# A change to a kernel

A Trainium2 kernel in Tile for eight cores. Each change is traced through the code before it is run; then its result is given, and at the end why.

## The inputs

From the reference program:

~~~python
kernel_name = 'mk_xattn_ffn_d1_seqx_r4_bd3beb'
~~~

The reference program's inputs, by name, type and shape, before any split over the cores:

~~~text
x: bfloat16 [2, 512, 256]
ctx_1024: bfloat16 [2, 1024, 256]
L0_xattn_Wq: bfloat16 [16, 256, 16]
L0_xattn_bq: bfloat16 [16, 16]
L0_xattn_Wk: bfloat16 [16, 256, 16]
L0_xattn_bk: bfloat16 [16, 16]
L0_xattn_Wv: bfloat16 [16, 256, 16]
L0_xattn_bv: bfloat16 [16, 16]
L0_xattn_Wo: bfloat16 [256, 256]
L0_xattn_bo: bfloat16 [256]
L0_ffn_router_w: bfloat16 [8, 256]
L0_ffn_w_fc: bfloat16 [8, 256, 1024]
L0_ffn_b_fc: bfloat16 [8, 1024]
L0_ffn_w_proj: bfloat16 [8, 1024, 256]
L0_ffn_b_proj: bfloat16 [8, 256]
~~~

## The kernel

This version passes the check below.

~~~python
import numpy as np
from concourse import mybir
import concourse.bass as bass
BF = mybir.dt.bfloat16
F32 = mybir.dt.float32
ALU = mybir.AluOpType
AF = mybir.ActivationFunctionType
AX = mybir.AxisListType
P = 128
HT = 64
def input_shard_spec():
    return {
        "x": ("core_a", ("core_b", "hbm"), None),
        "ctx_1024": ("core_a", None, None),
    }
def kernel(tc, ins, outs):
    nc = tc.nc
    out = outs[0]
    x_in = ins["x"][0]
    ctx_in = ins["ctx_1024"][0]
    cp = tc.alloc_tile_pool(name="const", bufs=1)
    wp = tc.alloc_tile_pool(name="wts", bufs=1)
    wk = tc.alloc_tile_pool(name="work", bufs=1)
    ep = tc.alloc_tile_pool(name="exps", bufs=6)
    psS = tc.alloc_tile_pool(name="psS", bufs=2, space=bass.MemoryType.PSUM)
    psM = tc.alloc_tile_pool(name="psM", bufs=3, space=bass.MemoryType.PSUM)
    psA = tc.alloc_tile_pool(name="psA", bufs=1, space=bass.MemoryType.PSUM)
    x_sb = wk.tile([P, 256], BF, name="x_sb")
    x_h = wk.tile([HT, 2, 256], BF, name="x_h")
    ctx_sb = wk.tile([P, 8, 256], BF, name="ctx_sb")
    wqr = wp.tile([P, 2, 8, 2, 16], BF, name="wqr")
    wkr = wp.tile([P, 2, 8, 2, 16], BF, name="wkr")
    wq = wp.tile([P, 2, 2, 8, 16], BF, name="wq")
    wkk = wp.tile([P, 2, 2, 8, 16], BF, name="wkk")
    wv = wp.tile([P, 16, 2, 16], BF, name="wv")
    wo = wp.tile([P, 2, 256], BF, name="wo")
    br1 = wp.tile([6, P], BF, name="br1")
    br2 = wp.tile([64, P], BF, name="br2")
    bo = wp.tile([1, 256], BF, name="bo")
    rw = wp.tile([8, 256], BF, name="rw")
    bp = wp.tile([1, 8, 256], BF, name="bp")
    wfc = [wp.tile([P, 2, 1024], BF, name=f"wfc{e}") for e in range(8)]
    wpr = [wp.tile([P, 8, 256], BF, name=f"wpr{e}") for e in range(8)]
    ones1 = cp.tile([1, P], BF, name="ones1")
    mhalf = cp.tile([P, 1], F32, name="mhalf")
    identf = cp.tile([P, P], F32, name="identf")
    identb = cp.tile([P, P], BF, name="identb")
    zz = cp.tile([P, 512], BF, name="zz")
    pmask = cp.tile([P, 2], F32, name="pmask")
    v_sb = wk.tile([P, 8, 16, 17], BF, name="v_sb")
    with tc.manual_schedule():
        ctx_v = ctx_in.rearrange("(p t) c -> p t c", p=P)
        wq_v = ins["L0_xattn_Wq"].rearrange("h (p j) d -> p h (j d)", j=2)
        wk_v = ins["L0_xattn_Wk"].rearrange("h (p j) d -> p h (j d)", j=2)
        wo_v = ins["L0_xattn_Wo"].rearrange("(r q d) c -> q r d c", q=2, d=16)
        nc.sync.dma_start(out=x_sb[:], in_=x_in)
        nc.scalar.dma_start(out=wkr[:, 0], in_=wk_v[:, 0:8])
        nc.sync.dma_start(out=ctx_sb[:, 0:4, :], in_=ctx_v[:, 0:4, :])
        nc.scalar.dma_start(out=wqr[:, 0], in_=wq_v[:, 0:8])
        nc.gpsimd.dma_start(out=br1[0:2, :], in_=ins["L0_xattn_bq"].rearrange("(g h) d -> g (h d)", g=2))
        nc.gpsimd.dma_start(out=br1[2:4, :], in_=ins["L0_xattn_bk"].rearrange("(g h) d -> g (h d)", g=2))
        nc.gpsimd.dma_start(out=br1[4:6, :].rearrange("q (r d) -> q r d", d=16),
                            in_=ins["L0_xattn_bv"].rearrange("(r q) d -> q r d", q=2))
        nc.sync.dma_start(out=ctx_sb[:, 4:8, :], in_=ctx_v[:, 4:8, :])
        nc.scalar.dma_start(out=wkr[:, 1], in_=wk_v[:, 8:16])
        nc.sync.dma_start(out=wv[:], in_=ins["L0_xattn_Wv"].rearrange("h (p j) d -> p h (j d)", j=2))
        nc.sync.dma_start(out=wqr[:, 1], in_=wq_v[:, 8:16])
        def load_fc(e):
            nc.sync.dma_start(out=wfc[e][:], in_=ins["L0_ffn_w_fc"][e].rearrange("(p j) h -> p j h", j=2))
        load_fc(0)
        for q in range(2):
            nc.sync.dma_start(out=wo[:, q, :], in_=wo_v[q])
        nc.sync.dma_start(out=br2[:], in_=ins["L0_ffn_b_fc"].rearrange("e (k p) -> (e k) p", p=P))
        nc.sync.dma_start(out=x_h[:], in_=x_in.rearrange("(f p) c -> p f c", f=2))
        nc.sync.dma_start(out=bo[:], in_=ins["L0_xattn_bo"].rearrange("(o c) -> o c", o=1))
        nc.sync.dma_start(out=rw[:], in_=ins["L0_ffn_router_w"][:, :])
        nc.sync.dma_start(out=bp[:], in_=ins["L0_ffn_b_proj"].rearrange("(o e) c -> o e c", o=1))
        for e in range(1, 8):
            load_fc(e)
        for e in range(8):
            nc.sync.dma_start(out=wpr[e][:], in_=ins["L0_ffn_w_proj"][e].rearrange("(k p) c -> p k c", p=P))
        nc.gpsimd.memset(identf[:], 0.0)
        nc.gpsimd.affine_select(out=identf[:], in_=identf[:], compare_op=ALU.not_equal, fill=1.0, base=0,
                                pattern=[[-1, P]], channel_multiplier=1)
        nc.gpsimd.memset(mhalf[:], -0.5)
        nc.vector.memset(zz[:], 0.0)
        nc.vector.memset(ones1[:], 1.0)
        nc.vector.tensor_copy(identb[:], identf[:])
        nc.vector.tensor_reduce(pmask[:], identf[:].rearrange("p (r q d) -> p q r d", q=2, d=16), axis=AX.XY, op=ALU.add)
        def stats(src, n, name):
            st = wk.tile([n, 6], F32, name=f"st_{name}")
            mv = wk.tile([n, 2], F32, name=f"mv_{name}")
            rs = wk.tile([n, 1], F32, name=f"rs_{name}")
            ve = wk.tile([n, 1], F32, name=f"ve_{name}")
            nc.vector.bn_stats(st[:], src)
            nc.vector.bn_aggr(mv[:], st[:])
            nc.vector.tensor_scalar(ve[:], mv[:, 1:2], 1e-5, None, ALU.add)
            nc.gpsimd.tensor_tensor(rs[:], ve[:], mhalf[0:n, :], ALU.pow)
            return mv, rs
        mv1, rs1 = stats(x_sb[:], P, "a")
        nc.gpsimd.tensor_copy(wq[:, 0].rearrange("p j h d -> p h j d"), wqr[:, 0])
        nc.gpsimd.tensor_copy(wkk[:, 0].rearrange("p j h d -> p h j d"), wkr[:, 0])
        nc.gpsimd.memset(v_sb[:, :, :, 16:17], 1.0)
        nc.gpsimd.tensor_copy(wkk[:, 1].rearrange("p j h d -> p h j d"), wkr[:, 1])
        nc.gpsimd.tensor_copy(wq[:, 1].rearrange("p j h d -> p h j d"), wqr[:, 1])
        ctxT = wk.tile([P, 2, 8, P], BF, name="ctxT")
        kT = wk.tile([P, 2, 8, P], BF, name="kT")
        qm = wk.tile([P, 2, 2, 2, HT], BF, name="qm")
        xn = wk.tile([P, 256], BF, name="xn")
        xnT = wk.tile([P, 2, P], BF, name="xnT")
        bcol1 = wp.tile([P, 6], F32, name="bcol1")
        def ctx_transpose(hf, on_act):
            tpc = psM.tile([P, 2, 4, P], BF, name=f"tpc{hf}", tag="m")
            for j in range(2):
                for t in range(4):
                    nc.tensor.transpose(tpc[:, j, t, :], ctx_sb[:, hf * 4 + t, j::2], identb[:])
            nc.vector.tensor_copy(ctxT[:, 0, hf * 4:hf * 4 + 4, :], tpc[:, 0])
            if on_act:
                nc.scalar.copy(ctxT[:, 1, hf * 4:hf * 4 + 4, :], tpc[:, 1])
            else:
                nc.vector.tensor_copy(ctxT[:, 1, hf * 4:hf * 4 + 4, :], tpc[:, 1])
        def k_proj(g, hf, on_act):
            kp = psM.tile([P, 4, P], F32, name=f"kp{g}{hf}", tag="m")
            for j in range(2):
                nc.tensor.matmul(kp[:], lhsT=wkk[:, g, j], rhs=ctxT[:, j, hf * 4:hf * 4 + 4, :],
                                 start=(j == 0), stop=(j == 1))
            dst = kT[:, g, hf * 4:hf * 4 + 4, :]
            if on_act:
                nc.scalar.activation(dst, kp[:], AF.Identity, bias=bcol1[:, 2 + g:3 + g])
            else:
                nc.vector.tensor_scalar(dst, kp[:], bcol1[:, 2 + g:3 + g], None, ALU.add)
        def v_proj(t2):
            vp = psM.tile([P, 2, 256], F32, name=f"vp{t2}", tag="m")
            for t in range(2):
                for j in range(2):
                    nc.tensor.matmul(vp[:, t, :], lhsT=ctxT[:, j, t2 * 2 + t, :], rhs=wv[:, :, j, :],
                                     start=(j == 0), stop=(j == 1))
            nc.vector.tensor_copy(v_sb[:, t2 * 2:t2 * 2 + 2, :, 0:16], vp[:].rearrange("p t (h d) -> p t h d", h=16))
        def q_proj(g):
            qp = psM.tile([P, P], F32, name=f"qp{g}", tag="m")
            for j in range(2):
                nc.tensor.matmul(qp[:], lhsT=wq[:, g, j], rhs=xnT[:, j, :], start=(j == 0), stop=(j == 1))
            for par in range(2):
                nc.vector.tensor_scalar(qm[:, g, :, par, :], qp[:].rearrange("p (f s) -> p f s", f=2),
                                        bcol1[:, g:g + 1], pmask[:, par:par + 1], ALU.add, ALU.mult)
        units = [(hf, g, t4, rp) for hf in range(2) for g in range(2) for t4 in range(2) for rp in range(2)]
        sps, ess = {}, {}
        avs = {}
        def S(u):
            hf, g, t4, rp = units[u]
            sp = psS.tile([P, 2, 4, 2 * HT], F32, name=f"sp{u}", tag="s")
            sps[u] = sp
            for b in range(4):
                for r in range(2):
                    i = rp * 2 + r
                    nc.tensor.matmul(sp[:, r, b, :], lhsT=kT[32 * i:32 * i + 32, g, t4 * 4 + b, :],
                                     rhs=qm[32 * i:32 * i + 32, g, hf, :, :], start=True, stop=True)
        def X(u):
            es = ep.tile([P, 2, 4, 2 * HT], BF, name=f"es{u}", tag="es")
            ess[u] = es
            nc.scalar.activation(es[:], sps[u][:], AF.Exp, scale=0.25)
        def AV(u):
            hf, g, t4, rp = units[u]
            first = u % 8 == 0
            if first:
                avs[hf] = psA.tile([P, 8, 34], F32, name=f"av{hf}", tag="av")
            av = avs[hf]
            for r in range(2):
                pr = g * 4 + rp * 2 + r
                for b in range(4):
                    t = t4 * 4 + b
                    nc.tensor.matmul(av[:, pr, :], lhsT=ess[u][:, r, b, :],
                                     rhs=v_sb[:, t, 2 * pr:2 * pr + 2, :],
                                     start=(first and r == 0 and b == 0), stop=(u % 8 == 7 and r == 1 and b == 3),
                                     skip_group_check=True)
        def warm(n):
            w = psA.tile([P, 512], F32, name="warm", tag="av")
            for _ in range(n):
                nc.tensor.matmul(w[:], lhsT=zz[:, 0:P], rhs=zz[:], start=True, stop=True)
        warm(6)
        ctx_transpose(0, True)
        tpb = psM.tile([P, 6], BF, name="tpb", tag="m")
        nc.tensor.transpose(tpb[:], br1[:], identb[0:6, 0:6])
        nc.vector.tensor_scalar(xn[:], x_sb[:], mv1[:, 0:1], rs1[:], ALU.subtract, ALU.mult)
        nc.vector.tensor_copy(bcol1[:], tpb[:])
        tpx = psM.tile([P, 2, P], BF, name="tpx1", tag="m")
        for j in range(2):
            nc.tensor.transpose(tpx[:, j, :], xn[:, j::2], identb[:])
        nc.vector.tensor_copy(xnT[:], tpx[:])
        k_proj(0, 0, True)
        q_proj(0)
        S(0)
        S(1)
        ctx_transpose(1, False)
        k_proj(0, 1, False)
        X(0)
        S(2)
        k_proj(1, 0, False)
        q_proj(1)
        X(1)
        S(3)
        v_proj(0)
        v_proj(1)
        X(2)
        S(4)
        AV(0)
        AV(1)
        v_proj(2)
        v_proj(3)
        X(3)
        S(5)
        AV(2)
        k_proj(1, 1, False)
        AV(3)
        bcol2 = wp.tile([P, 64], F32, name="bcol2")
        rwT = wp.tile([P, 2, 8], F32, name="rwT")
        bvb = wp.tile([P, 2, HT], BF, name="bvb")
        xres = wk.tile([HT, 2, 256], F32, name="xres")
        acc = [wk.tile([P, 256], F32, name=f"acc{hf}") for hf in range(2)]
        fin = wk.tile([P, 256], BF, name="fin")
        def side_a():
            tp = psM.tile([P, 64], BF, name="tpb2", tag="m")
            nc.tensor.transpose(tp[:], br2[:], identb[0:64, 0:64])
            nc.vector.tensor_copy(bcol2[:], tp[:])
            tpr = psM.tile([P, 2, 8], BF, name="tpr", tag="m")
            for j in range(2):
                nc.tensor.transpose(tpr[:, j, :], rw[:, j::2], identb[0:8, 0:8])
            nc.vector.tensor_copy(rwT[:], tpr[:])
            for hf in range(2):
                nc.gpsimd.memset(acc[hf][HT:P, :], 0.0)
        def side_b():
            nc.vector.tensor_copy(bvb[:], bcol1[:, 4:6].unsqueeze(2).to_broadcast([P, 2, HT]))
            bvo = psM.tile([HT, 256], F32, name="bvo", tag="m")
            nc.tensor.matmul(bvo[:], lhsT=ones1[:, 0:HT], rhs=bo[:], start=True, stop=False)
            for q in range(2):
                nc.tensor.matmul(bvo[:], lhsT=bvb[:, q, :], rhs=wo[:, q, :], start=False, stop=(q == 1))
            for hf in range(2):
                nc.vector.tensor_tensor(xres[:, hf, :], bvo[:], x_h[:, hf, :], ALU.add)
        xbT = [wk.tile([P, 2, HT], BF, name=f"xbT{hf}") for hf in range(2)]
        csel = [wk.tile([P, 4], F32, name=f"csel{hf}") for hf in range(2)]
        def chain(hf):
            st = {}
            def c1():
                av = avs[hf]
                rden = wk.tile([P, 8], F32, name=f"rden{hf}")
                at = wk.tile([P, 8, 16], F32, name=f"at{hf}")
                for par in range(2):
                    sl = slice(par * HT, par * HT + HT)
                    o = par * 17
                    nc.vector.reciprocal(rden[sl, :], av[sl, :, o + 16])
                    nc.vector.tensor_tensor(at[sl], av[sl, :, o:o + 16],
                                            rden[sl, :].unsqueeze(2).to_broadcast([HT, 8, 16]), ALU.mult)
                st["at"] = at
            def c2():
                tpa = psM.tile([P, P], F32, name=f"tpa{hf}", tag="m")
                nc.tensor.transpose(tpa[:], st["at"][:], identf[:])
                hi = wk.tile([P, 2, HT], BF, name=f"ahi{hf}")
                lo = wk.tile([P, 2, HT], BF, name=f"alo{hf}")
                nc.vector.tensor_copy(hi[:], tpa[:].rearrange("p (q s) -> p q s", q=2))
                nc.vector.tensor_tensor(lo[:], tpa[:].rearrange("p (q s) -> p q s", q=2), hi[:], ALU.subtract)
                st["hl"] = (hi, lo)
            def c3():
                op = psM.tile([HT, 256], F32, name=f"op{hf}", tag="m")
                k = 0
                for a in st["hl"]:
                    for q in range(2):
                        nc.tensor.matmul(op[:], lhsT=a[:, q, :], rhs=wo[:, q, :], start=(k == 0), stop=(k == 3))
                        k += 1
                nc.vector.tensor_tensor(acc[hf][0:HT, :], op[:], xres[:, hf, :], ALU.add)
                mv, rs = stats(acc[hf][0:HT, :], HT, f"b{hf}")
                st["mv"], st["rs"] = mv, rs
            def c4():
                xb = wk.tile([HT, 256], BF, name=f"xb{hf}")
                xf = wk.tile([HT, 256], F32, name=f"xf{hf}")
                nc.vector.tensor_scalar(xb[:], acc[hf][0:HT, :], st["mv"][:, 0:1], st["rs"][:], ALU.subtract, ALU.mult)
                nc.vector.tensor_scalar(xf[:], acc[hf][0:HT, :], st["mv"][:, 0:1], st["rs"][:], ALU.subtract, ALU.mult)
                tp = psM.tile([P, 2, HT], BF, name=f"tpxb{hf}", tag="m")
                for j in range(2):
                    nc.tensor.transpose(tp[:, j, :], xb[:, j::2], identb[0:HT, 0:HT])
                nc.vector.tensor_copy(xbT[hf][:], tp[:])
                st["xf"] = xf
            def c5():
                tp = psM.tile([P, 2, HT], F32, name=f"tpxf{hf}", tag="m")
                for j in range(2):
                    nc.tensor.transpose(tp[:, j, :], st["xf"][:, j::2], identf[0:HT, 0:HT])
                xfT = wk.tile([P, 2, HT], F32, name=f"xfT{hf}")
                nc.vector.tensor_copy(xfT[:], tp[:])
                st["xfT"] = xfT
            def c6():
                lg = psM.tile([P, 8], F32, name=f"lg{hf}", tag="m")
                for q in range(2):
                    for j in range(2):
                        nc.tensor.matmul(lg[q * HT:q * HT + HT, :], lhsT=st["xfT"][:, j, :], rhs=rwT[:, j, :],
                                         start=(j == 0), stop=(j == 1))
                l_sb = wk.tile([P, 8], F32, name=f"l_sb{hf}")
                m8 = wk.tile([P, 8], F32, name=f"m8{hf}")
                sm = wk.tile([P, 1], F32, name=f"sm{hf}")
                th = wk.tile([P, 8], F32, name=f"th{hf}")
                mk = wk.tile([P, 8], F32, name=f"mk{hf}")
                nc.vector.tensor_copy(l_sb[:], lg[:])
                nc.vector.max(m8[:], l_sb[:])
                nc.vector.tensor_scalar(sm[:], m8[:, 0:1], m8[:, 1:2], -0.5, ALU.add, ALU.mult)
                nc.scalar.activation(th[:], l_sb[:], AF.Tanh, bias=sm[:])
                nc.vector.tensor_scalar(mk[:], l_sb[:], m8[:, 1:2], 0.5, ALU.is_ge, ALU.mult)
                for q in range(2):
                    sl = slice(q * HT, q * HT + HT)
                    nc.vector.scalar_tensor_tensor(csel[hf][sl, :], th[sl, q::2], 1.0, mk[sl, q::2], ALU.add, ALU.mult)
            return [c1, c2, c3, c4, c5, c6]
        gls = {}
        hbs = {}
        def fc_mm(dst, hf, e):
            for k in range(8):
                for j in range(2):
                    nc.tensor.matmul(dst[:, k, :], lhsT=wfc[e][:, j, k * P:(k + 1) * P],
                                     rhs=xbT[hf][:, j, :], start=(j == 0), stop=(j == 1))
        def hb_of(hf, pr):
            if (hf, pr) not in hbs:
                hbs[hf, pr] = ep.tile([P, 16, HT], BF, name=f"hb{hf}{pr}", tag="hb")
            return hbs[hf, pr]
        def fc1(hf, e):
            pr = e // 2
            hp = psM.tile([P, 8, HT], F32, name=f"hq{hf}{e}", tag="m")
            fc_mm(hp, hf, e)
            nc.vector.tensor_tensor(hb_of(hf, pr)[:, (e % 2) * 8:(e % 2) * 8 + 8, :], hp[:],
                                    bcol2[:, e * 8:e * 8 + 8].unsqueeze(2).to_broadcast([P, 8, HT]), ALU.add)
        def fc(hf, pr):
            hp = psS.tile([P, 16, HT], F32, name=f"hp{hf}{pr}", tag="s")
            for e in range(2):
                fc_mm(hp[:, e * 8:e * 8 + 8, :], hf, 2 * pr + e)
            nc.vector.tensor_tensor(hb_of(hf, pr)[:], hp[:],
                                    bcol2[:, pr * 16:pr * 16 + 16].unsqueeze(2).to_broadcast([P, 16, HT]), ALU.add)
        def gelu(hf, pr):
            gl = ep.tile([P, 16, HT], BF, name=f"gl{hf}{pr}", tag="gl")
            nc.scalar.activation(gl[:], hbs[hf, pr][:], AF.Gelu_apprx_tanh)
            gls[hf, pr] = gl
        def proj(hf, pr):
            yp = psM.tile([P, 256], F32, name=f"yp{hf}{pr}", tag="m")
            gl = gls[hf, pr]
            for q in range(2):
                nc.tensor.matmul(yp[q * HT:q * HT + HT, :], lhsT=ones1[:, 0:HT], rhs=bp[:, 2 * pr + q, :],
                                 start=True, stop=False, skip_group_check=True)
            for k in range(8):
                for q in range(2):
                    nc.tensor.matmul(yp[q * HT:q * HT + HT, :], lhsT=gl[:, q * 8 + k, :], rhs=wpr[2 * pr + q][:, k, :],
                                     start=False, stop=(k == 7), skip_group_check=True)
            nc.vector.scalar_tensor_tensor(acc[hf][:], yp[:], csel[hf][:, pr:pr + 1], acc[hf][:], ALU.mult, ALU.add)
        def finish(hf):
            nc.vector.tensor_tensor(fin[hf * HT:hf * HT + HT, :], acc[hf][0:HT, :], acc[hf][HT:P, :], ALU.add)
        cA = chain(0)
        cB = chain(1)
        hooks = {4: [side_a], 5: [side_b], 8: [cA[0], cA[1]], 9: [cA[2]], 11: [cA[3]], 12: [cA[4], lambda: fc1(0, 0)],
                 13: [cA[5], lambda: fc1(0, 1)], 14: [lambda: fc1(0, 2)], 15: [lambda: fc1(0, 3)]}
        for u in range(4, 16):
            X(u)
            if u + 2 < 16:
                S(u + 2)
            AV(u)
            for f in hooks.get(u, ()):
                f()
        cB[0]()
        gelu(0, 0)
        gelu(0, 1)
        fc(0, 2)
        cB[1]()
        fc(0, 3)
        cB[2]()
        proj(0, 0)
        gelu(0, 2)
        cB[3]()
        gelu(0, 3)
        proj(0, 1)
        cB[4]()
        fc(1, 0)
        cB[5]()
        gelu(1, 0)
        fc(1, 1)
        gelu(1, 1)
        proj(0, 2)
        fc(1, 2)
        gelu(1, 2)
        proj(0, 3)
        finish(0)
        fc(1, 3)
        gelu(1, 3)
        for pr in range(4):
            proj(1, pr)
        finish(1)
    every = wk.tile([P, 8, 256], BF, name="every")
    with tc.collective(replica_groups=[list(range(8))], shared_outs=[every[:]], sems=1) as cc:
        (recv,) = cc.sems
        cc.remote_dma_broadcast_einops(every[:], fin[:], remote_sem=recv, repeat="R p f -> S p R f")
        cc.wait_inc(recv, 16, acquire=[every[:]])
    out_v = out[:, :, :].flatten_outer_dims().rearrange("(r p) c -> p r c", p=P)
    nc.sync.dma_start(out=out_v, in_=every[:])
    for p in (psA, psM, psS, ep, wk, wp, cp):
        p.release()
~~~

## The check

Each version is built for the chip and then run in the instruction-level simulator with its race detector on. The run must end, and the outputs must be finite and agree with the reference within bounds. A version can fail by a data race, a semaphore race, a deadlock, NaN or inf, wrong values, a read of memory that it has not written, or a refusal by the build. The simulator fills memory that was never written with NaN and refuses most reads of bytes that still belong to an earlier tile. Tile gives a tile its slot at its first write; tiles of one tag take their slots in the order in which the code first writes them, while other ready work may be reordered; a deadlock over slots is found when the kernel is built.

## Change 1, to the kernel above

~~~diff
--- before.py
+++ after.py
@@ -21,7 +21,7 @@
     cp = tc.alloc_tile_pool(name="const", bufs=1)
     wp = tc.alloc_tile_pool(name="wts", bufs=1)
     wk = tc.alloc_tile_pool(name="work", bufs=1)
-    ep = tc.alloc_tile_pool(name="exps", bufs=6)
+    ep = tc.alloc_tile_pool(name="exps", bufs=8)
     psS = tc.alloc_tile_pool(name="psS", bufs=2, space=bass.MemoryType.PSUM)
     psM = tc.alloc_tile_pool(name="psM", bufs=3, space=bass.MemoryType.PSUM)
     psA = tc.alloc_tile_pool(name="psA", bufs=1, space=bass.MemoryType.PSUM)
@@ -34,8 +34,8 @@
     wkk = wp.tile([P, 2, 2, 8, 16], BF, name="wkk")
     wv = wp.tile([P, 16, 2, 16], BF, name="wv")
     wo = wp.tile([P, 2, 256], BF, name="wo")
-    br1 = wp.tile([6, P], BF, name="br1")
-    br2 = wp.tile([64, P], BF, name="br2")
+    br1 = wp.tile([4, P], BF, name="br1")
+    br2 = wp.tile([66, P], BF, name="br2")
     bo = wp.tile([1, 256], BF, name="bo")
     rw = wp.tile([8, 256], BF, name="rw")
     bp = wp.tile([1, 8, 256], BF, name="bp")
@@ -46,6 +46,8 @@
     identf = cp.tile([P, P], F32, name="identf")
     identb = cp.tile([P, P], BF, name="identb")
     zz = cp.tile([P, 512], BF, name="zz")
+    hmask = cp.tile([P, 8], F32, name="hmask")
+    junk = cp.tile([P, 1], BF, name="junk")
     pmask = cp.tile([P, 2], F32, name="pmask")
     v_sb = wk.tile([P, 8, 16, 17], BF, name="v_sb")
     with tc.manual_schedule():
@@ -54,23 +56,26 @@
         wk_v = ins["L0_xattn_Wk"].rearrange("h (p j) d -> p h (j d)", j=2)
         wo_v = ins["L0_xattn_Wo"].rearrange("(r q d) c -> q r d c", q=2, d=16)
         nc.sync.dma_start(out=x_sb[:], in_=x_in)
-        nc.scalar.dma_start(out=wkr[:, 0], in_=wk_v[:, 0:8])
-        nc.sync.dma_start(out=ctx_sb[:, 0:4, :], in_=ctx_v[:, 0:4, :])
+        nc.scalar.dma_start(out=ctx_sb[:, 0:4, :], in_=ctx_v[:, 0:4, :])
+        nc.sync.dma_start(out=wkr[:, 0], in_=wk_v[:, 0:8])
         nc.scalar.dma_start(out=wqr[:, 0], in_=wq_v[:, 0:8])
+        nc.sync.dma_start(out=ctx_sb[:, 4:8, :], in_=ctx_v[:, 4:8, :])
+        nc.sync.dma_start(out=wv[:], in_=ins["L0_xattn_Wv"].rearrange("h (p j) d -> p h (j d)", j=2))
+        nc.sync.dma_start(out=wkr[:, 1], in_=wk_v[:, 8:16])
+        nc.sync.dma_start(out=wqr[:, 1], in_=wq_v[:, 8:16])
+        nc.gpsimd.dma_start(out=br1[2:4, :], in_=ins["L0_xattn_bk"].rearrange("(g h) d -> g (h d)", g=2))
         nc.gpsimd.dma_start(out=br1[0:2, :], in_=ins["L0_xattn_bq"].rearrange("(g h) d -> g (h d)", g=2))
-        nc.gpsimd.dma_start(out=br1[2:4, :], in_=ins["L0_xattn_bk"].rearrange("(g h) d -> g (h d)", g=2))
-        nc.gpsimd.dma_start(out=br1[4:6, :].rearrange("q (r d) -> q r d", d=16),
-                            in_=ins["L0_xattn_bv"].rearrange("(r q) d -> q r d", q=2))
-        nc.sync.dma_start(out=ctx_sb[:, 4:8, :], in_=ctx_v[:, 4:8, :])
-        nc.scalar.dma_start(out=wkr[:, 1], in_=wk_v[:, 8:16])
-        nc.sync.dma_start(out=wv[:], in_=ins["L0_xattn_Wv"].rearrange("h (p j) d -> p h (j d)", j=2))
-        nc.sync.dma_start(out=wqr[:, 1], in_=wq_v[:, 8:16])
+        nc.gpsimd.memset(identf[:], 0.0)
+        nc.gpsimd.affine_select(out=identf[:], in_=identf[:], compare_op=ALU.not_equal, fill=1.0, base=0,
+                                pattern=[[-1, P]], channel_multiplier=1)
         def load_fc(e):
             nc.sync.dma_start(out=wfc[e][:], in_=ins["L0_ffn_w_fc"][e].rearrange("(p j) h -> p j h", j=2))
         load_fc(0)
         for q in range(2):
             nc.sync.dma_start(out=wo[:, q, :], in_=wo_v[q])
-        nc.sync.dma_start(out=br2[:], in_=ins["L0_ffn_b_fc"].rearrange("e (k p) -> (e k) p", p=P))
+        nc.sync.dma_start(out=br2[0:64, :], in_=ins["L0_ffn_b_fc"].rearrange("e (k p) -> (e k) p", p=P))
+        nc.sync.dma_start(out=br2[64:66, :].rearrange("q (r d) -> q r d", d=16),
+                          in_=ins["L0_xattn_bv"].rearrange("(r q) d -> q r d", q=2))
         nc.sync.dma_start(out=x_h[:], in_=x_in.rearrange("(f p) c -> p f c", f=2))
         nc.sync.dma_start(out=bo[:], in_=ins["L0_xattn_bo"].rearrange("(o c) -> o c", o=1))
         nc.sync.dma_start(out=rw[:], in_=ins["L0_ffn_router_w"][:, :])
@@ -79,14 +84,10 @@
             load_fc(e)
         for e in range(8):
             nc.sync.dma_start(out=wpr[e][:], in_=ins["L0_ffn_w_proj"][e].rearrange("(k p) c -> p k c", p=P))
-        nc.gpsimd.memset(identf[:], 0.0)
-        nc.gpsimd.affine_select(out=identf[:], in_=identf[:], compare_op=ALU.not_equal, fill=1.0, base=0,
-                                pattern=[[-1, P]], channel_multiplier=1)
+        nc.vector.memset(zz[:], 0.0)
+        nc.scalar.activation(junk[:], zz[:, 0:1], AF.Exp)
         nc.gpsimd.memset(mhalf[:], -0.5)
-        nc.vector.memset(zz[:], 0.0)
         nc.vector.memset(ones1[:], 1.0)
-        nc.vector.tensor_copy(identb[:], identf[:])
-        nc.vector.tensor_reduce(pmask[:], identf[:].rearrange("p (r q d) -> p q r d", q=2, d=16), axis=AX.XY, op=ALU.add)
         def stats(src, n, name):
             st = wk.tile([n, 6], F32, name=f"st_{name}")
             mv = wk.tile([n, 2], F32, name=f"mv_{name}")
@@ -97,38 +98,43 @@
             nc.vector.tensor_scalar(ve[:], mv[:, 1:2], 1e-5, None, ALU.add)
             nc.gpsimd.tensor_tensor(rs[:], ve[:], mhalf[0:n, :], ALU.pow)
             return mv, rs
+        nc.vector.tensor_copy(identb[:], identf[:])
         mv1, rs1 = stats(x_sb[:], P, "a")
+        nc.vector.tensor_reduce(hmask[:], identf[:].rearrange("p (h d) -> p h d", d=16), axis=AX.X, op=ALU.add)
+        nc.vector.tensor_reduce(pmask[:], hmask[:].rearrange("p (r q) -> p q r", q=2), axis=AX.X, op=ALU.add)
+        nc.gpsimd.tensor_copy(wkk[:, 0].rearrange("p j h d -> p h j d"), wkr[:, 0])
         nc.gpsimd.tensor_copy(wq[:, 0].rearrange("p j h d -> p h j d"), wqr[:, 0])
-        nc.gpsimd.tensor_copy(wkk[:, 0].rearrange("p j h d -> p h j d"), wkr[:, 0])
         nc.gpsimd.memset(v_sb[:, :, :, 16:17], 1.0)
         nc.gpsimd.tensor_copy(wkk[:, 1].rearrange("p j h d -> p h j d"), wkr[:, 1])
         nc.gpsimd.tensor_copy(wq[:, 1].rearrange("p j h d -> p h j d"), wqr[:, 1])
         ctxT = wk.tile([P, 2, 8, P], BF, name="ctxT")
         kT = wk.tile([P, 2, 8, P], BF, name="kT")
-        qm = wk.tile([P, 2, 2, 2, HT], BF, name="qm")
+        qm = wk.tile([P, 2, 2, HT], BF, name="qm")
+        qbd = wk.tile([P, 2, 8, HT], BF, name="qbd")
         xn = wk.tile([P, 256], BF, name="xn")
         xnT = wk.tile([P, 2, P], BF, name="xnT")
-        bcol1 = wp.tile([P, 6], F32, name="bcol1")
-        def ctx_transpose(hf, on_act):
+        bcol1 = wp.tile([P, 4], F32, name="bcol1")
+        def ctx_transpose(hf):
             tpc = psM.tile([P, 2, 4, P], BF, name=f"tpc{hf}", tag="m")
             for j in range(2):
                 for t in range(4):
                     nc.tensor.transpose(tpc[:, j, t, :], ctx_sb[:, hf * 4 + t, j::2], identb[:])
-            nc.vector.tensor_copy(ctxT[:, 0, hf * 4:hf * 4 + 4, :], tpc[:, 0])
-            if on_act:
-                nc.scalar.copy(ctxT[:, 1, hf * 4:hf * 4 + 4, :], tpc[:, 1])
-            else:
-                nc.vector.tensor_copy(ctxT[:, 1, hf * 4:hf * 4 + 4, :], tpc[:, 1])
-        def k_proj(g, hf, on_act):
+            nc.scalar.copy(ctxT[:, 0, hf * 4:hf * 4 + 4, :], tpc[:, 0])
+            nc.vector.tensor_copy(ctxT[:, 1, hf * 4:hf * 4 + 4, :], tpc[:, 1])
+        kps = {}
+        def k_mm(g, hf):
             kp = psM.tile([P, 4, P], F32, name=f"kp{g}{hf}", tag="m")
             for j in range(2):
                 nc.tensor.matmul(kp[:], lhsT=wkk[:, g, j], rhs=ctxT[:, j, hf * 4:hf * 4 + 4, :],
                                  start=(j == 0), stop=(j == 1))
-            dst = kT[:, g, hf * 4:hf * 4 + 4, :]
+            kps[g, hf] = kp
+        def k_ev(g, hf, lo, hi, on_act):
+            dst = kT[:, g, hf * 4 + lo:hf * 4 + hi, :]
+            src = kps[g, hf][:, lo:hi, :]
             if on_act:
-                nc.scalar.activation(dst, kp[:], AF.Identity, bias=bcol1[:, 2 + g:3 + g])
+                nc.scalar.activation(dst, src, AF.Identity, bias=bcol1[:, 2 + g:3 + g])
             else:
-                nc.vector.tensor_scalar(dst, kp[:], bcol1[:, 2 + g:3 + g], None, ALU.add)
+                nc.vector.tensor_scalar(dst, src, bcol1[:, 2 + g:3 + g], None, ALU.add)
         def v_proj(t2):
             vp = psM.tile([P, 2, 256], F32, name=f"vp{t2}", tag="m")
             for t in range(2):
@@ -136,91 +142,113 @@
                     nc.tensor.matmul(vp[:, t, :], lhsT=ctxT[:, j, t2 * 2 + t, :], rhs=wv[:, :, j, :],
                                      start=(j == 0), stop=(j == 1))
             nc.vector.tensor_copy(v_sb[:, t2 * 2:t2 * 2 + 2, :, 0:16], vp[:].rearrange("p t (h d) -> p t h d", h=16))
-        def q_proj(g):
+        qps = {}
+        def q_mm(g):
             qp = psM.tile([P, P], F32, name=f"qp{g}", tag="m")
             for j in range(2):
                 nc.tensor.matmul(qp[:], lhsT=wq[:, g, j], rhs=xnT[:, j, :], start=(j == 0), stop=(j == 1))
+            qps[g] = qp
+        def q_bd(g):
+            nc.vector.scalar_tensor_tensor(qbd[:, g], qps[g][:, 0:HT].unsqueeze(1).to_broadcast([P, 8, HT]),
+                                           bcol1[:, g:g + 1], hmask[:].unsqueeze(2).to_broadcast([P, 8, HT]),
+                                           ALU.add, ALU.mult)
+        def q_m(g):
             for par in range(2):
-                nc.vector.tensor_scalar(qm[:, g, :, par, :], qp[:].rearrange("p (f s) -> p f s", f=2),
+                nc.vector.tensor_scalar(qm[:, g, par, :], qps[g][:, HT:P],
                                         bcol1[:, g:g + 1], pmask[:, par:par + 1], ALU.add, ALU.mult)
-        units = [(hf, g, t4, rp) for hf in range(2) for g in range(2) for t4 in range(2) for rp in range(2)]
+        units = [(hf, g, tq) for hf in range(2) for g in range(2) for tq in range(4)]
         sps, ess = {}, {}
         avs = {}
         def S(u):
-            hf, g, t4, rp = units[u]
+            hf, g, tq = units[u]
             sp = psS.tile([P, 2, 4, 2 * HT], F32, name=f"sp{u}", tag="s")
             sps[u] = sp
-            for b in range(4):
-                for r in range(2):
-                    i = rp * 2 + r
-                    nc.tensor.matmul(sp[:, r, b, :], lhsT=kT[32 * i:32 * i + 32, g, t4 * 4 + b, :],
-                                     rhs=qm[32 * i:32 * i + 32, g, hf, :, :], start=True, stop=True)
+            if hf == 0:
+                for t in range(2):
+                    nc.tensor.matmul(sp[:, t], lhsT=kT[:, g, tq * 2 + t, :], rhs=qbd[:, g], start=True, stop=True)
+            else:
+                for ii in range(2):
+                    for t in range(2):
+                        for i in (ii * 2, ii * 2 + 1):
+                            tt = (t + i) % 2
+                            nc.tensor.matmul(sp[:, tt, i, :], lhsT=kT[32 * i:32 * i + 32, g, tq * 2 + tt, :],
+                                             rhs=qm[32 * i:32 * i + 32, g], start=True, stop=True)
         def X(u):
             es = ep.tile([P, 2, 4, 2 * HT], BF, name=f"es{u}", tag="es")
             ess[u] = es
             nc.scalar.activation(es[:], sps[u][:], AF.Exp, scale=0.25)
         def AV(u):
-            hf, g, t4, rp = units[u]
+            hf, g, tq = units[u]
             first = u % 8 == 0
             if first:
                 avs[hf] = psA.tile([P, 8, 34], F32, name=f"av{hf}", tag="av")
             av = avs[hf]
-            for r in range(2):
-                pr = g * 4 + rp * 2 + r
-                for b in range(4):
-                    t = t4 * 4 + b
-                    nc.tensor.matmul(av[:, pr, :], lhsT=ess[u][:, r, b, :],
-                                     rhs=v_sb[:, t, 2 * pr:2 * pr + 2, :],
-                                     start=(first and r == 0 and b == 0), stop=(u % 8 == 7 and r == 1 and b == 3),
+            for t in range(2):
+                for i in range(4):
+                    pr = g * 4 + i
+                    nc.tensor.matmul(av[:, pr, :], lhsT=ess[u][:, t, i, :],
+                                     rhs=v_sb[:, tq * 2 + t, 2 * pr:2 * pr + 2, :],
+                                     start=(first and t == 0 and i == 0), stop=(u % 8 == 7 and t == 1 and i == 3),
                                      skip_group_check=True)
+        wtile = psA.tile([P, 512], F32, name="warm", tag="av")
         def warm(n):
-            w = psA.tile([P, 512], F32, name="warm", tag="av")
             for _ in range(n):
-                nc.tensor.matmul(w[:], lhsT=zz[:, 0:P], rhs=zz[:], start=True, stop=True)
+                nc.tensor.matmul(wtile[:], lhsT=zz[:, 0:P], rhs=zz[:], start=True, stop=True)
         warm(6)
-        ctx_transpose(0, True)
-        tpb = psM.tile([P, 6], BF, name="tpb", tag="m")
-        nc.tensor.transpose(tpb[:], br1[:], identb[0:6, 0:6])
+        ctx_transpose(0)
         nc.vector.tensor_scalar(xn[:], x_sb[:], mv1[:, 0:1], rs1[:], ALU.subtract, ALU.mult)
-        nc.vector.tensor_copy(bcol1[:], tpb[:])
         tpx = psM.tile([P, 2, P], BF, name="tpx1", tag="m")
         for j in range(2):
             nc.tensor.transpose(tpx[:, j, :], xn[:, j::2], identb[:])
         nc.vector.tensor_copy(xnT[:], tpx[:])
-        k_proj(0, 0, True)
-        q_proj(0)
+        tpb = psM.tile([P, 4], BF, name="tpb", tag="m")
+        nc.tensor.transpose(tpb[:], br1[:], identb[0:4, 0:4])
+        nc.vector.tensor_copy(bcol1[:], tpb[:])
+        k_mm(0, 0)
+        k_ev(0, 0, 0, 2, True)
+        q_mm(0)
+        q_bd(0)
+        k_ev(0, 0, 2, 4, True)
+        ctx_transpose(1)
+        k_mm(0, 1)
         S(0)
         S(1)
-        ctx_transpose(1, False)
-        k_proj(0, 1, False)
+        k_ev(0, 1, 0, 4, False)
         X(0)
+        q_m(0)
+        v_proj(0)
         S(2)
-        k_proj(1, 0, False)
-        q_proj(1)
         X(1)
+        k_mm(1, 0)
+        k_ev(1, 0, 0, 4, False)
         S(3)
-        v_proj(0)
+        X(2)
+        q_mm(1)
+        q_bd(1)
         v_proj(1)
-        X(2)
         S(4)
+        X(3)
+        k_mm(1, 1)
+        k_ev(1, 1, 0, 4, False)
+        S(5)
+        q_m(1)
+        X(4)
+        v_proj(2)
         AV(0)
+        S(6)
+        X(5)
+        v_proj(3)
         AV(1)
-        v_proj(2)
-        v_proj(3)
-        X(3)
-        S(5)
-        AV(2)
-        k_proj(1, 1, False)
-        AV(3)
-        bcol2 = wp.tile([P, 64], F32, name="bcol2")
+        S(7)
+        bcol2 = wp.tile([P, 66], F32, name="bcol2")
         rwT = wp.tile([P, 2, 8], F32, name="rwT")
         bvb = wp.tile([P, 2, HT], BF, name="bvb")
         xres = wk.tile([HT, 2, 256], F32, name="xres")
         acc = [wk.tile([P, 256], F32, name=f"acc{hf}") for hf in range(2)]
         fin = wk.tile([P, 256], BF, name="fin")
         def side_a():
-            tp = psM.tile([P, 64], BF, name="tpb2", tag="m")
-            nc.tensor.transpose(tp[:], br2[:], identb[0:64, 0:64])
+            tp = psM.tile([P, 66], BF, name="tpb2", tag="m")
+            nc.tensor.transpose(tp[:], br2[:], identb[0:66, 0:66])
             nc.vector.tensor_copy(bcol2[:], tp[:])
             tpr = psM.tile([P, 2, 8], BF, name="tpr", tag="m")
             for j in range(2):
@@ -229,7 +257,7 @@
             for hf in range(2):
                 nc.gpsimd.memset(acc[hf][HT:P, :], 0.0)
         def side_b():
-            nc.vector.tensor_copy(bvb[:], bcol1[:, 4:6].unsqueeze(2).to_broadcast([P, 2, HT]))
+            nc.vector.tensor_copy(bvb[:], bcol2[:, 64:66].unsqueeze(2).to_broadcast([P, 2, HT]))
             bvo = psM.tile([HT, 256], F32, name="bvo", tag="m")
             nc.tensor.matmul(bvo[:], lhsT=ones1[:, 0:HT], rhs=bo[:], start=True, stop=False)
             for q in range(2):
@@ -348,15 +376,17 @@
             nc.vector.tensor_tensor(fin[hf * HT:hf * HT + HT, :], acc[hf][0:HT, :], acc[hf][HT:P, :], ALU.add)
         cA = chain(0)
         cB = chain(1)
-        hooks = {4: [side_a], 5: [side_b], 8: [cA[0], cA[1]], 9: [cA[2]], 11: [cA[3]], 12: [cA[4], lambda: fc1(0, 0)],
-                 13: [cA[5], lambda: fc1(0, 1)], 14: [lambda: fc1(0, 2)], 15: [lambda: fc1(0, 3)]}
-        for u in range(4, 16):
+        sched = {6: ["S8", "AV2", "AV3"], 7: ["S9", "AV4", "AV5"], 8: ["S10", "AV6", side_a], 9: ["S11", "AV7", cA[0], cA[1], side_b],
+                 10: ["S12", cA[2], "AV8"], 11: ["S13", "AV9", "AV10"], 12: ["S14", cA[3], "AV11"],
+                 13: ["S15", cA[4], "AV12", lambda: fc1(0, 0)], 14: [cA[5], lambda: fc1(0, 1), "AV13"],
+                 15: ["AV14", lambda: fc1(0, 2), lambda: fc1(0, 3), "AV15"]}
+        for u in range(6, 16):
             X(u)
-            if u + 2 < 16:
-                S(u + 2)
-            AV(u)
-            for f in hooks.get(u, ()):
-                f()
+            for f in sched[u]:
+                if isinstance(f, str):
+                    (S if f[0] == "S" else AV)(int(f.lstrip("SAV")))
+                else:
+                    f()
         cB[0]()
         gelu(0, 0)
         gelu(0, 1)
~~~

### Trace

1. The diff in order.
   - `ep` goes from 6 to 8 bufs (tags es, hb, gl).
   - `br1` shrinks to 4 rows. `br2` grows to 66 rows, and bv moves into `br2[64:66]`.
   - `hmask` and `junk` are new.
   - DMAs are reordered between queues, and the `identf` build moves earlier.
   - An Exp into `junk` is added.
   - `pmask` is derived from `hmask`.
   - `qm` loses its hf axis, and `qbd` is new.
   - `ctx_transpose` always splits between ScalarE and VectorE.
   - `k_proj` becomes `k_mm`/`k_ev`, and `q_proj` becomes `q_mm`/`q_bd`/`q_m` (tag m).
   - `units` becomes (hf, g, tq). `S` has two branches writing `sp` (tag s, two banks), and `AV` is re-indexed.
   - `wtile` is made once (tag av).
   - The prologue is reordered, `bcol2` has 66 columns, and `sched` replaces `hooks`.

2. Space. `es`, `hb` and `gl` are 2048 bytes each, so `ep` goes from 36,864 to 49,152 bytes. The FFN weights take 65,536, and the rest is tens of KiB, far below the usable 208 KiB. PSUM is psS 2×2 banks, psM 3 and psA 1, so 8 of 8, unchanged.

3. Biases. Do the moved bv rows reach their reader? `br2[0:64]` and `br2[64:66]` are both loaded, so `nc.tensor.transpose(tp[:], br2[:], identb[0:66, 0:66])` reads 66 written rows. `bcol2[:, 64:66]` is written in `side_a` (u=8) and read in `side_b` (u=9). `br1` rows 0:2 are q and 2:4 are k, so `bcol1[:, 2 + g:3 + g]` still names k. All are written before use.

4. Masks. `hmask[p,h]` sums `identf` over 16 columns, giving 1 where p//16 = h. `pmask[p,q]` sums `hmask` over h = 2r+q, the same parity mask as before. `junk` reads `zz` after its memset, and nothing reads `junk`.

5. `q_bd`: one PSUM tensor input (`qps[g][:, 0:HT]`, broadcast over 8), one SBUF input and a [P,1] scalar. The Trainium skill allows VectorE at most one PSUM tensor input, so this is legal. The value is (q+b) where p belongs to head h, else 0. With K=128, `kT^T · qbd` gives column h·64+s, that is i=h//2, par=h%2. `AV` reads `ess[u][:, t, i, :]` with heads 2pr and 2pr+1, pr=g*4+i, so the indices agree. Output [4,128] against moving [8,64] is 512 elements, exactly bank t.

6. Readiness of `S`. S(0) needs kT t=0,1 and S(1) needs 2,3; both `k_ev(0,0,…)` precede them. S(2) needs t=4,5, with `k_ev(0,1,0,4)` before it. S(4) follows `k_ev(1,0)` and `q_bd(1)`. S(6) follows `k_ev(1,1)`. S(8) and S(12) follow `q_m(0)` and `q_m(1)`. None reads unwritten data.

7. psM slots, three. tpc0, tpx1, tpb, kp00, qp0, tpc1 and kp01 come in order. kp01 needs kp00 freed by ScalarE's second `k_ev`, which waits on nothing later. qp0 lives until `q_m(0)`, queued before `v_proj(0)`. qp1 lives over vp1 and kp11, leaving two slots cycling. No cycle of waits.

8. psS and es. Each S(u+2) follows X(u): S(2) after X(0), S(7) after X(5), S(15) after X(13). X(8) reuses es0 after AV(0). X(15) reuses es7 after AV(7) at u=9.

9. psA. `wtile` is not used after `warm(6)`. av0 is first written in AV(0), AV(7) runs at u=9 and then `cA[0]` reads it. AV(8), at u=10, creates av1 after that read. One `start` per half clears the bank's bits, and the other columns then overwrite and accumulate. The single-start scheme holds with t outer and i inner.

10. `sched` strings. `"S10".lstrip("SAV")` gives "10" and `"AV6"` gives "6". AV indices 2..15 each occur once, ascending, and S 8..15 too. `cA[2]` (u=10) follows `side_b`. `fc1(0, 0)` (u=13) follows `cA[3]` (u=12), which writes `xbT[0]`.

11. The second branch of `S`, hf=1. `lhsT=kT[32 * i:32 * i + 32, …]` has K=32, so i selects row tile i. `sp[:, tt, i, :]` lies in bank tt, since t strides 512 fp32 = 2 KiB. With `tt = (t + i) % 2`, S(8) issues:
    - ii=0: (i0,b0), (i1,b1), (i0,b1), (i1,b0)
    - ii=1: (i2,b0), (i3,b1), (i2,b1), (i3,b0)

    Can two row tiles write one bank at the same time?

12. Matmuls four and five are i1 into bank 0 and i2 into bank 0. Rows 32–63 and 64–95 are disjoint, and all 128 output partitions are shared, so the quadrants are the same. The Trainium skill's TensorE page says matmuls on different row groups run concurrently, starting about 4 ns apart. Two and three, i1 then i0, both into bank 1, also differ in row tile.

13. Does something order them? Both are on one queue, and in-order start and end do not stop overlap. The Trainium skill's PSUM page says two TensorE writes from different row tiles into one bank × quadrant collide and that software must synchronise them; disjoint columns do not help. Tile gives two TensorE instructions queue order only, and names different row tiles into one bank as the exception, wanting a PSUM tile for each row tile. No wait stands between these matmuls.

14. The earlier code differed here: its `sp[:, r, b, :]` with i=rp*2+r gave each row tile its own bank within a tile. Now each bank of `sp` receives four row tiles, in S(8) through S(15). The `(t + i) % 2` rotation separates only the first two members of each group. The hf=0 branch uses K=128, spanning all row groups, so it has no concurrent partner.

15. Weighing. Indices, lifetimes, slots and operand rules all close. The one open place is hf=1 of `S`: adjacent matmuls of disjoint row tiles writing one PSUM bank with nothing between them. It recurs in each of eight units on every schedule. Forecast: a PSUM bank conflict reported as a race, first at S(8). The doubt is whether the check models row-tile concurrency; otherwise the values come out right.

Verdict before the run: it fails with a data race (chance of passing: 40 in 100).

### Result

The version failed with a data race.

~~~text
concourse.bass_interp.WorkerRaceCondition: Worker process crashed during simulation: 1 (exit code 1), 2 (exit code 1), 3 (exit code 1), 4 (exit code 1), 5 (exit code 1), 6 (exit code 1), 7 (exit code 1), 8 (exit code 1)
Worker 1 raised bass_rust.PsumBankConflict: PSUM bank conflict (core 0): PE WRITE(sp8_377) and the earlier PE WRITE(sp8_377) both use PSUM bank 1, partitions 0-31, and nothing orders them: the earlier instruction is PE instruction #174 and engine PE is only synchronized with PE instructions through #142. PSUM collision: two Tensor Engine matmuls from different row tiles (stationary operands at SBUF partitions 32 and 0, tiling mode 32x128) write the same PSUM bank quadrant (partitions 0-127 and 0-127) without ordering. The PE array runs different row tiles of one tiling mode concurrently; on tr [cut]
Prior Instruction I-379 :  PE Matmult out=[dt.float32@sp8_377_set+640:[[1024, 128], [1, 128]]] in=[dt.bfloat16@qm_216_set+8192:[[256, 32], [1, 128]], dt.bfloat16@kT_215_set+65664:[[2048, 32], [1, 128]]] start_tensor_calc=True stop_tensor_calc=True tile_size=(32, 128) tile_position=(32, 0) ldweights=False  layer=timed_kernel
Current Instruction I-380 :  PE Matmult out=[dt.float32@sp8_377_set+512:[[1024, 128], [1, 128]]] in=[dt.bfloat16@qm_216_set:[[256, 32], [1, 128]], dt.bfloat16@kT_215_set+128:[[2048, 32], [1, 128]]] start_tensor_calc=True stop_tensor_calc=True tile_size=(32, 128) tile_position=(0, 0) ldweights=False  layer=timed_kernel
Prior Instruction Traceback:
File "kernel.py", line 387, in kernel
(S if f[0] == "S" else AV)(int(f.lstrip("SAV")))
File "kernel.py", line 174, in S
nc.tensor.matmul(sp[:, tt, i, :], lhsT=kT[32 * i:32 * i + 32, g, tq * 2 + tt, :],
~~~

## Trying a fix

Steps 11 to 14 found this fault. The message names step 12's second pair: in `sp8`, I-379 (row tile 32, offset 640) precedes I-380 (row tile 0, offset 512), both in bank 1. A repair must give each bank one row tile; regrouping hf=1 does so without waits.

~~~diff
--- before.py
+++ after.py
@@ -168,10 +168,9 @@
                     nc.tensor.matmul(sp[:, t], lhsT=kT[:, g, tq * 2 + t, :], rhs=qbd[:, g], start=True, stop=True)
             else:
-                for ii in range(2):
-                    for t in range(2):
-                        for i in (ii * 2, ii * 2 + 1):
-                            tt = (t + i) % 2
-                            nc.tensor.matmul(sp[:, tt, i, :], lhsT=kT[32 * i:32 * i + 32, g, tq * 2 + tt, :],
-                                             rhs=qm[32 * i:32 * i + 32, g], start=True, stop=True)
+                for b in range(4):
+                    for r in range(2):
+                        i = (tq % 2) * 2 + r
+                        nc.tensor.matmul(sp[:, r, b, :], lhsT=kT[32 * i:32 * i + 32, g, (tq // 2) * 4 + b, :],
+                                         rhs=qm[32 * i:32 * i + 32, g], start=True, stop=True)
         def X(u):
             es = ep.tile([P, 2, 4, 2 * HT], BF, name=f"es{u}", tag="es")
@@ -186,7 +185,10 @@
             for t in range(2):
                 for i in range(4):
-                    pr = g * 4 + i
+                    if hf == 0:
+                        pr, tv = g * 4 + i, tq * 2 + t
+                    else:
+                        pr, tv = g * 4 + (tq % 2) * 2 + t, (tq // 2) * 4 + i
                     nc.tensor.matmul(av[:, pr, :], lhsT=ess[u][:, t, i, :],
-                                     rhs=v_sb[:, tq * 2 + t, 2 * pr:2 * pr + 2, :],
+                                     rhs=v_sb[:, tv, 2 * pr:2 * pr + 2, :],
                                      start=(first and t == 0 and i == 0), stop=(u % 8 == 7 and t == 1 and i == 3),
                                      skip_group_check=True)
~~~

In hf=1 each `sp` bank now gets four matmuls of one row tile, and slot reuse waits for the Exp that read the earlier tile. `AV` follows the new layout: per g, four units of eight pairs cover 4 head pairs times 8 context tiles once. `kT`, `qm` and `v_sb` are complete before S(8) and AV(8), and tile counts and space stay the same. The remaining risk is a later fault that the stopped run never reached. Chance of passing: 88 in 100.

The patched version passed the check.

The run confirms the regrouping of hf=1 and the matching indices of `AV`; the patched version was not run on a chip. The patch cures the fault and adds no wait. It gives up hf=1's split by two context tiles: a unit now takes four tiles and half of the head pairs of its g. In the try, "A repair must give each bank one row tile" is too strong: a wait between the row tiles would also order them.

## Why change 1 failed

The Trainium skill's PSUM page gives the rule: different row tiles may not write one bank × quadrant at the same time, and queue order does not keep them apart. Before the change, `sp[:, r, b, :]` with `i = rp * 2 + r` protected these lines, since r chose the bank and each bank of a tile had one row tile.

The fault is one of the chip too: that page measured error 1004 for such pairs at 4 or more fp32 columns, and these write 128. This kernel on a chip: not run.

The trace in hindsight. The forecast was right. Steps 11 to 13 decided it, and the reported pair is the one that step 12 calls "i1 then i0, both into bank 1", at S(8) as step 15 said.

One sentence of step 14 is false: the rotation "separates only the first two members of each group". Members three and four are also in different banks, (i0,b1) then (i1,b0). Among neighbours in issue order, the clash lies between members two and three, and between four and five across the groups.

The first result settles step 15's doubt: the check does model concurrent row tiles. Step 15's clause that otherwise the values come out right stays untested, since the failing version stopped at the race.

To carry over. When a change reassigns matmuls whose operands cover only some of the array's row groups, K=32 here, list bank, quadrants and row tile for each in issue order, including across group boundaries. Writes of different row tiles of one tiling mode into one bank × quadrant must be ordered by more than the queue, for instance by a wait, whatever columns they write; otherwise give them different banks.
